# A change to a kernel

A Trainium2 kernel in raw Bass. Each change is traced through the code before it is run; then its result is given, and at the end why.

## The inputs

From the reference program:

~~~python
kernel_name = 'mk_adj_preln_d2_adj_512_d3a94c'
~~~

The reference program's inputs, by name, type and shape:

~~~text
x: float32 [128, 128, 512]
adj: bool [128, 128, 128]
L0_gnn_map_w: float32 [512, 512]
L0_gnn_map_b: float32 [512]
L0_gnn_q_w: float32 [512, 512]
L0_gnn_q_b: float32 [512]
L0_gnn_k_w: float32 [512, 512]
L0_gnn_k_b: float32 [512]
L0_gnn_gcn_map_w: float32 [512, 512]
L0_gnn_gcn_map_b: float32 [512]
L0_gnn_gcn_W: float32 [64, 64]
L1_gnn_Wq: float32 [512, 256]
L1_gnn_Wk: float32 [512, 256]
L1_gnn_Wv: float32 [512, 256]
L1_gnn_Wo: float32 [256, 512]
L1_gnn_bo: float32 [512]
~~~

## The kernel

This version passes the check below. Parts that the changes do not touch are left out, as marked.

~~~python
from contextlib import ExitStack
import numpy as np
import concourse.bass as bass
from concourse import mybir
from concourse.alu_op_type import AluOpType as ALU
ACT = mybir.ActivationFunctionType
AX_X = mybir.AxisListType.X
F32 = mybir.dt.float32
F32R = mybir.dt.float32r
BF16 = mybir.dt.bfloat16
F16 = mybir.dt.float16
I32 = mybir.dt.int32
U8 = mybir.dt.uint8
P = 128
B, D = 128, 512
KT = D // P
QUAD = 4
GROUPS = B // QUAD
DH = 64
H0, H1 = 8, 4
PAIRS0, PAIRS1 = H0 // 2, H1 // 2
INNER = H1 * DH
HB = 4
VW = DH + 2
# ... lines 25 to 28 left out
SCALE = DH ** -0.5
# ... lines 30 to 32 left out
FLOAT_MAX = 3.4028234e38
# ... lines 34 to 42 left out
def count(n):
    return BASE + n
# ... lines 45 to 66 left out
    link(tt(vh, v, minus_half, ALU.mult), plain=True)
# ... lines 68 to 77 left out
def layer_norm_factors(nc, pool, ln_chain, first, passed, st, consts):
# ... lines 79 to 82 left out
    link(tt(var, var, eps, ALU.add))
    rsqrt_steps(nc, link, rstd, var, vh, a, minus_half, three_halves)
    link(tt(nbias, mean, rstd, ALU.mult))
    link(tt(nbias, nbias, minus_one, ALU.mult))
def first_factors(nc, pool, bn_done, ln_chain, g, ln_st, consts, passed):
    pool.wait_ge(bn_done, count(2 * QUAD * (g + 1)))
# ... lines 89 to 99 stand in the diff
        ins = nc.gpsimd.memset(consts[:, n], value)
    ins.then_inc(sem, 1)
def rounds(eng, body, peeled=1):
# ... lines 103 to 106 left out
    for pair in range(pairs - peeled, pairs):
        last = pair == pairs - 1
        body(pair, 0, True, not last)
        body(pair, 1, not last, not last)
def split_products(pe, out, lhs_hi, lhs_lo, rhs_hi, rhs_lo, kts):
    last = None
    n = 0
    for kt in range(kts):
        for a, b in ((lhs_hi, rhs_hi), (lhs_hi, rhs_lo), (lhs_lo, rhs_hi)):
            last = pe.matmul(out, a(kt), b(kt), start=(n == 0), stop=(n == 3 * kts - 1))
# ... lines 117 to 123 left out
def layer0(nc, next_layer, next_weights, x, adj, map_w, map_wT, map_b, q_wT, q_b, k_wT, k_b, gmap_w, gmap_b, gcn_WT, x1):
    with ExitStack() as ctx:
        def sb(name, shape, dt=F32):
            return ctx.enter_context(nc.sbuf_tensor(name, shape, dt))
        def bank(name):
            return ctx.enter_context(nc.psum_tensor(name, [P, 512], F32))
        def sem(name):
            return ctx.enter_context(nc.semaphore(name))
        w_hi = {k: sb(f"w{k}_hi", [P, KT, D], F32R) for k in "qkmv"}
        w_lo = {k: sb(f"w{k}_lo", [P, KT, D], F32R) for k in "qkmv"}
        ident = next_layer["ident"]
        mb = sb("mb", [P, D])
        vb = sb("vb", [P, D])
        qb = sb("qb", [P, KT])
        kb = sb("kb", [P, KT])
# ... lines 139 to 145 stand in the diff
        gb_rows = qk[:, 5 * KT * D + P:5 * KT * D + P + KT * P].rearrange("p (k n) -> p k n", k=KT)
        hT_hi = sb("hT_hi", [P, KT, QUAD * P], F32R)
        hT_lo = sb("hT_lo", [P, KT, QUAD * P], F32R)
        xg = next_layer["xg"]
        h = sb("h", [P, 2, D])
        ln_st = next_layer["ln_st"]
        m_sb = sb("m_sb", [P, QUAD, D])
        bias_rows = m_sb[:, 0:2]
        sq = sb("sq", [P, D])
        norm_st = sb("norm_st", [P, 4, H0])
# ... lines 156 to 162 stand in the diff
        v_st = sb("v_st", [P, 4])
        v_scale = sb("v_scale", [P, 2])
# ... lines 165 to 167 left out
        mask = sb("mask", [P, 2, QUAD, P], BF16)
        bound = sb("bound", [P, 2, QUAD])
        negmax = sb("negmax", [P, 2, HB])
        zsum = sb("zsum", [P, 4, HB])
        probs = sb("probs", [P, HB, P])
        cprobs = sb("cprobs", [P, HB, P])
        cpT_hi = sb("cpT_hi", [P, HB, P], F16)
        cpT_lo = sb("cpT_lo", [P, HB, P], F16)
        epi_st = sb("epi_st", [P, 2, HB])
# ... lines 177 to 183 stand in the diff
        mapT_loaded, map_loaded, q_loaded, k_loaded, g_loaded = (sem(f"{n}_loaded") for n in ("mapT", "map", "q", "k", "g"))
        mask_loaded = [sem(f"mask_loaded{n}") for n in range(2)]
        xres_loaded = [sem(f"xres_loaded{n}") for n in range(2)]
# ... lines 187 to 200 stand in the diff
        v_bound, scale_chain, scale_done, sq_w_done = (sem(n) for n in ("v_bound", "scale_chain", "scale_done", "sq_w_done"))
        EPI_OPS = 4
# ... lines 203 to 262 left out
        def _(pool):
            for s in (*pool_sems, *o_stored, next_layer["ln_chain"]):
# ... lines 265 to 271 stand in the diff
            nc.gpsimd.memset(exponent[:], EXPONENT_BITS).then_inc(s_ident, 1)
            nc.gpsimd.memset(ones_col[:], 1.0)
            small_constants(nc, consts, s_ident)
            pool.wait_ge(s_ident, 4)
            def convert_mask(pair, par):
                t = 2 * pair + par
                pool.wait_ge(mask_loaded[par], 16 * (pair + 1))
                pool.wait_ge(negmax_done, count(2 * QUAD * (t - 1)) if not isinstance(t, int) or t else BASE)
# ... lines 280 to 296 left out
            def add_residual(t, j):
                pool.wait_ge(xres_loaded[j % 2], 16 * (2 * t + j // 2 + 1))
                pool.wait_ge(epi_chain, count(EPI_OPS * (8 * t + 2 * j + 2)))
                nc.gpsimd.tensor_tensor(o_sb[:, j % 2], o_sb[:, j % 2], xres[:, j % 2], ALU.add).then_inc(res_done, 1)
            first_factors(nc, pool, bn_done, ln_chain, 0, ln_st, consts, passed_pool)
            convert_mask(0, 0)
# ... lines 303 to 310 stand in the diff
            link(nc.gpsimd.tensor_scalar(bound2, bound2, 1e-30, None, ALU.max))
            rsqrt_steps(nc, link, y, bound2, half, tmp, consts[:, 0, 0:1], consts[:, 1, 0:1])
            first_factors(nc, pool, bn_done, ln_chain, 1, ln_st, consts, passed_pool)
# ... lines 314 to 335 left out
        def _(act):
            for s in act_sems:
                act.sem_inc(s, BASE)
            def relu(g, j):
                act.wait_ge(ln_chain, count(LN_OPS * (QUAD * g + j + 1)))
                act.wait_ge(th_ready, count(QUAD * g + j - 1))
                nc.scalar.activation(h[:, j % 2], xg[:, j], ACT.Relu, bias=ln_st[:, j, 11:12],
                                     scale=ln_st[:, j, 10:11]).then_inc(relu_done, 1)
            def hT_high(g, j):
                act.wait_ge(th_ready, count(QUAD * g + j + 1))
                nc.scalar.copy(hT_hi[:, :, j * P:(j + 1) * P],
                               ps_th[:].rearrange("p (k n) -> p k n", k=KT)).then_inc(hhi_done, 1)
            def q_copy(g, par, b):
                act.wait_ge(pj_ready, count(16 * g + 2 * b + 1))
# ... lines 350 to 357 stand in the diff
                nc.scalar.activation(sq[:], m_sb[:, j], ACT.Square).then_inc(sq_done, 1)
            def nT_copy(g, j):
                act.wait_ge(tn_ready, count(QUAD * g + j + 1))
                nc.scalar.activation(nT[:, j % 2, 0], ps_tn[:].rearrange("p (k n) -> p k n", k=KT), ACT.Copy,
                                     scale=F16_SCALE).then_inc(nT_done, 1)
            def v_high(g, par, j):
                act.wait_ge(v_done, count(QUAD * g + j + 1))
                dst = v_hi[:, vslot(par, j)].rearrange("p (h c) -> p h c", h=H0)[:, :, 0:DH]
                nc.scalar.copy(dst, v32[:].rearrange("p (h c) -> p h c", h=H0)).then_inc(vhi_done, 1)
            def exps(t, u, epilogues_behind=1):
                n = 8 * t + u
                act.wait_ge(negmax_done, count(n + 1))
                act.wait_ge(cp_done, count(n))
# ... lines 371 to 377 stand in the diff
                n = 8 * t + u
                act.wait_ge(pt_ready, count(n + 1))
                act.wait_ge(av_ready, count(n))
                nc.scalar.activation(cpT_hi[:], ps_pt[:].rearrange("p (h n) -> p h n", h=HB), ACT.Copy,
                                     scale=F16_SCALE).then_inc(cph_done, 1)
            for n, kind in enumerate(["q"] * KT + ["k"] * KT + ["v"] * KT):
# ... lines 384 to 387 left out
                nc.scalar.activation(w_hi[kind][:, n % KT, :], ps_pj[n % 2][:], ACT.Copy,
                                     scale=SCALE if kind == "q" else 1.0).then_inc(prep_hi, 1)
            act.wait_ge(mapT_loaded, 16)
            nc.scalar.copy(w_hi["m"][:], raw_mapT).then_inc(prep_hi, 1)
# ... lines 392 to 398 stand in the diff
            for j in range(QUAD):
                if j < 3:
# ... lines 401 to 449 left out
        def _(dve):
            for s in (*dve_sems, next_layer["bn_done"]):
                dve.sem_inc(s, BASE)
            nc.vector.memset(gb_rows, 0.0).then_inc(prep_zero, 1)
            def stats(g, j):
                dve.wait_ge(x_loaded, 16 * (g + 1))
                row_stats(nc, dve, xg[:, j], ln_st[:, j], bn_done, count(2 * (QUAD * g + j)), passed_dve)
            def hT_low(g, j):
                dve.wait_ge(hhi_done, count(QUAD * g + j + 1))
# ... lines 459 to 468 stand in the diff
            def v_copy(g, par, j):
                dve.wait_ge(pj_ready, count(16 * g + 8 + 2 * j + 2))
                dve.wait_ge(vlo_done, count(QUAD * g + j))
                nc.vector.scalar_tensor_tensor(v32[:], ps_pj[1][:], v_scale[:, 0:1], vb[:], ALU.mult,
                                               ALU.add).then_inc(v_done, 1)
            def head_sums(g, j):
                dve.wait_ge(sq_done, count(QUAD * g + j + 1))
                nc.vector.tensor_reduce(norm_st[:, 0], sq[:].rearrange("p (h c) -> p h c", h=H0), AX_X,
                                        ALU.add).then_inc(sum_done, 1)
            def normalise(g, j):
                heads = m_sb[:, j].rearrange("p (h c) -> p h c", h=H0)
# ... lines 480 to 492 stand in the diff
                dve.wait_ge(cp_done, count(8 * t + u))
                mask_scores(nc, dve, s_ready, count(8 * t + u + 1), passed_dve, probs, ps_s, mask[:, par, u // 2],
                            negmax[:, u % 2]).then_inc(negmax_done, 1)
# ... lines 496 to 505 stand in the diff
                                               cpT_hi[:], ALU.mult, ALU.subtract).then_inc(cpl_done, 1)
            def epilogue(t, u):
                n = 8 * t + u
                j, half = u // 2, u % 2
                first = count(EPI_OPS * n)
                av = ps_av[:].rearrange("p (h n) -> p h n", h=HB)
                den, rec = epi_st[:, 0], epi_st[:, 1]
                dve.wait_ge(av_ready, count(n + 1))
# ... lines 514 to 533 left out
            for n, kind in enumerate(["q"] * KT + ["k"] * KT + ["v"] * KT):
# ... lines 535 to 541 left out
                if n == KT:
                    dve.wait_ge(const_loaded, 16 * 7)
                    dve.wait_ge(prep_zero, 2)
                    for b in range(KT):
                        ins = nc.vector.tensor_scalar(gb_rows[:, b], gb_rows[:, b], bcols[:, 3, b:b + 1], None, ALU.add)
                    ins.then_inc(prep_bias, 1)
                    mapped_bias(bias_rows[:, 0], raw_q, 1)
                if n == KT + 1:
                    mapped_bias(bias_rows[:, 1], raw_k, 1 + KT)
            dve.wait_ge(prep_hi, 3 * KT + 1)
            for kt in range(KT):
# ... lines 553 to 577 stand in the diff
            nc.vector.tensor_tensor(v_scale[:, 0:1].bitcast(I32), v_st[:, 1:2].bitcast(I32), exponent[:],
                                    ALU.bitwise_and).then_inc(scale_done, 1)
            dve.wait_ge(scale_done, 2)
            nc.vector.reciprocal(v_scale[:, 1:2], v_scale[:, 0:1])
            nc.vector.tensor_scalar(vb[:], vb[:], v_scale[:, 0:1], None, ALU.mult).then_inc(scale_done, 1)
            dve.wait_ge(scale_done, 3)
            for j in range(QUAD):
# ... lines 585 to 587 left out
                if j < 3:
                    head_sums(0, j)
# ... lines 590 to 596 stand in the diff
                    select_similar(t, par, u)
                    if u > 0:
                        cpT_low(t, u - 1)
                    if u < 7:
                        row_max(t, par, u + 1)
                    if u < 2:
                        normalise(t, 2 + u)
# ... lines 604 to 610 stand in the diff
                        j = u - 2
                        dve.wait_ge(next_layer["x_loaded"][j], 16)
                        row_stats(nc, dve, xg[:, j], ln_st[:, j], next_layer["bn_done"], count(2 * j), passed_dve)
                cpT_low(t, 7)
                epilogue(t, 7)
            def body(pair, par, proj, ahead):
# ... lines 617 to 621 left out
                for u in range(8):
# ... lines 623 to 634 left out
                    if u == 0:
                        head_sums(t, 3)
# ... lines 637 to 647 stand in the diff
                        hT_low(t + 2, 3)
                    if u < 7 or proj:
# ... lines 650 to 653 left out
        def _(pe):
            for s in pe_sems:
                pe.sem_inc(s, BASE)
            def h_transpose(g, j):
                pe.wait_ge(relu_done, count(QUAD * g + j + 1))
                pe.wait_ge(hlo_done, count(QUAD * g + j))
                for kt in range(KT):
                    mm = nc.tensor.transpose(ps_th[:, kt * P:(kt + 1) * P], h[:, j % 2, kt * P:(kt + 1) * P], ident[:])
# ... lines 662 to 668 left out
            def by_channel(kind, b, out):
                cols = slice(b * P, (b + 1) * P)
                split_products(nc.tensor, out, lambda k: w_hi[kind][:, k, cols], lambda k: w_lo[kind][:, k, cols],
                               lambda k: hT_hi[:, k, :], lambda k: hT_lo[:, k, :], KT).then_inc(pj_ready, 1)
            def by_node(kind, j, out):
                cols = slice(j * P, (j + 1) * P)
                split_products(nc.tensor, out, lambda k: hT_hi[:, k, cols], lambda k: hT_lo[:, k, cols],
                               lambda k: w_hi[kind][:, k, :], lambda k: w_lo[kind][:, k, :], KT).then_inc(pj_ready, 1)
            def project_q(g, b):
                if b == 0:
                    pe.wait_ge(hlo_done, count(QUAD * g + QUAD))
                    pe.wait_ge(m_done, count(QUAD * g))
                else:
                    pe.wait_ge(q_done, count(QUAD * g + b))
                by_channel("q", b, ps_pj[0][:])
            def project_k(g, b):
# ... lines 685 to 692 stand in the diff
                    pe.wait_ge(q_done, count(QUAD * g + QUAD))
                else:
                    pe.wait_ge(m_done, count(QUAD * g + j))
# ... lines 696 to 703 stand in the diff
            def scores(t, par, u):
                n = 8 * t + u
                j, half = u // 2, u % 2
# ... lines 707 to 730 stand in the diff
                pe.wait_ge(cpl_done, count(n))
                for hh in range(HB):
                    mm = nc.tensor.transpose(ps_pt[:, hh * P:(hh + 1) * P], cprobs[:, hh], ident[:])
                mm.then_inc(pt_ready, 1)
            def weigh_values(t, par, u):
                n = 8 * t + u
                j, half = u // 2, u % 2
                pe.wait_ge(cpl_done, count(n + 1))
                pe.wait_ge(epi_chain, count(EPI_OPS * n))
                pe.wait_ge(vlo_done, count(QUAD * t + j + 1))
# ... lines 741 to 747 stand in the diff
            for n in range(3 * KT):
                if n < QUAD:
# ... lines 750 to 761 left out
                rows = slice((n % KT) * P, (n % KT + 1) * P)
                if n < 2 * KT:
                    rhs = raw_q if n < KT else raw_k
                    for mk in range(KT):
                        mm = nc.tensor.matmul(out[:], raw_map[:, mk, rows], rhs[:, mk, :], start=(mk == 0), stop=(mk == KT - 1))
                else:
                    for pr in range(PAIRS0):
                        mm = nc.tensor.matmul(out[:, pr * P:(pr + 1) * P], raw_g[:, pr, rows], gw_bd, start=True, stop=True)
                mm.then_inc(prep_mm, 1)
# ... lines 771 to 780 stand in the diff
                project_q(0, b)
                project_k(0, b)
                if b == 0:
                    pe.wait_ge(sq_w_done, 1)
                    for kt in range(KT):
                        mm = nc.tensor.matmul(ps_pt[:], ones[:], w_squares[:, kt, :], start=(kt == 0), stop=(kt == KT - 1))
                    mm.then_inc(prep_mm, 1)
            pe.wait_ge(prep_lo, 4 * KT)
# ... lines 789 to 834 left out
def layer1(nc, prepared, x1, adj, bo, out):
    with ExitStack() as ctx:
        def sb(name, shape, dt=F32):
            return ctx.enter_context(nc.sbuf_tensor("l1_" + name, shape, dt))
        def bank(name):
            return ctx.enter_context(nc.psum_tensor("l1_" + name, [P, 512], F32))
        def sem(name):
            return ctx.enter_context(nc.semaphore("l1_" + name))
        widths = {"q": (KT, INNER), "k": (KT, INNER), "v": (KT, INNER), "o": (PAIRS1, D)}
        w_hi = {k: sb(f"w{k}_hi", [P, *s], F32R) for k, s in widths.items()}
        w_lo = {k: sb(f"w{k}_lo", [P, *s], F32R) for k, s in widths.items()}
        raw = {k: dst for k, (dst, _) in zip("qkvo", prepared["weights"])}
# ... lines 847 to 853 stand in the diff
        xg = prepared["xg"]
        h = sb("h", [P, 2, D])
# ... lines 856 to 858 left out
        mask = sb("mask", [P, 2, QUAD, P], BF16)
        negmax = sb("negmax", [P, 2, HB])
        zsum = sb("zsum", [P, 2, HB])
        rec = sb("rec", [P, HB])
        probs = sb("probs", [P, HB, P])
        nprobs = sb("nprobs", [P, HB, P])
        npT = sb("npT", [P, HB, P])
        aT_hi = sb("aT_hi", [P, PAIRS1, P], F32R)
# ... lines 867 to 873 stand in the diff
        x_loaded, bn_done, ln_chain = prepared["x_loaded"], prepared["bn_done"], prepared["ln_chain"]
# ... lines 875 to 887 stand in the diff
        xrt = x1.rearrange("(g j) p d -> g j p d", j=QUAD)
        adjt = adj.rearrange("(g j) p d -> g p j d", j=QUAD)
        outt = out.rearrange("(g j) p d -> g j p d", j=QUAD)
        block = ctx.enter_context(nc.Block())
# ... lines 892 to 952 left out
        def _(act):
            for s in act_sems:
                act.sem_inc(s, BASE)
            def relu(g, j):
                act.wait_ge(ln_chain, count(LN_OPS * (QUAD * g + j + 1)))
                act.wait_ge(th_ready, count(QUAD * g + j - 1))
                nc.scalar.activation(h[:, j % 2], xg[:, j], ACT.Relu, bias=ln_st[:, j, 11:12],
                                     scale=ln_st[:, j, 10:11]).then_inc(relu_done, 1)
            def hT_high(g, par, j):
                act.wait_ge(th_ready, count(QUAD * g + j + 1))
                nc.scalar.copy(hT_hi[:, par, :, j * P:(j + 1) * P],
                               ps_th[:].rearrange("p (k n) -> p k n", k=KT)).then_inc(hhi_done, 1)
            def qk_copy(g, par, c):
                act.wait_ge(qk_ready, count(QUAD * g + c + 1))
# ... lines 967 to 973 stand in the diff
                act.wait_ge(np_done, count(n))
                for hh in range(HB):
                    last = nc.scalar.activation(probs[:, hh], probs[:, hh], ACT.Exp, bias=negmax[:, u % 2, hh:hh + 1], scale=-1.0,
                                                accum_out=zsum[:, u % 2, hh:hh + 1])
                last.then_inc(exp_done, 1)
            def npT_copy(t, u):
                n = QUAD * t + u
                act.wait_ge(pt_ready, count(n + 1))
# ... lines 982 to 1019 left out
        def _(dve):
            for s in dve_sems:
                dve.sem_inc(s, BASE)
            def stats(g, j):
                dve.wait_ge(x_loaded[j], 16 * (g + 1))
                row_stats(nc, dve, xg[:, j], ln_st[:, j], bn_done, count(2 * (QUAD * g + j)), passed_dve)
            def hT_low(g, par, j):
                dve.wait_ge(hhi_done, count(QUAD * g + j + 1))
# ... lines 1028 to 1036 stand in the diff
            def row_max(t, par, u):
                if u == 0:
                    dve.wait_ge(mask_ready, count(t + 1))
                dve.wait_ge(np_done, count(QUAD * t + u))
                mask_scores(nc, dve, s_ready, count(QUAD * t + u + 1), passed_dve, probs, ps_s, mask[:, par, u],
                            negmax[:, u % 2]).then_inc(negmax_done, 1)
# ... lines 1043 to 1055 left out
            def add_residual(t, u):
# ... lines 1057 to 1059 left out
                nc.vector.tensor_tensor(o_sb[:, u % 2], ps_o[:], xres[:, u % 2], ALU.add).then_inc(out_done, 1)
            for n, k in enumerate("qkvo"):
                dve.wait_ge(prep_hi, n + 1)
                nc.vector.scalar_tensor_tensor(w_lo[k][:], raw[k], SCALE if k == "q" else 1.0,
                                               w_hi[k][:].bitcast(F32), ALU.mult, ALU.subtract).then_inc(prep_lo, 1)
# ... lines 1065 to 1075 stand in the diff
                    stats(2, 0)
            row_max(0, 0, 0)
            stats(2, 1)
            normalise(0, 0)
            hT_low(2, 0, 0)
# ... lines 1081 to 1088 stand in the diff
                    if proj:
                        aT_low(t, u)
                    if u < QUAD - 1 or proj:
# ... lines 1092 to 1105 left out
        def _(pe):
            for s in pe_sems:
                pe.sem_inc(s, BASE)
            def h_transpose(g, j):
                pe.wait_ge(relu_done, count(QUAD * g + j + 1))
                pe.wait_ge(hlo_done, count(QUAD * g + j))
                for kt in range(KT):
                    mm = nc.tensor.transpose(ps_th[:, kt * P:(kt + 1) * P], h[:, j % 2, kt * P:(kt + 1) * P], ident[:])
                mm.then_inc(th_ready, 1)
            def project_qk(g, par, c):
# ... lines 1116 to 1123 stand in the diff
                cols = slice((c // 2) * P, (c // 2 + 1) * P)
                split_products(nc.tensor, ps_pj[0][:], lambda k: w_hi[kind][:, k, cols], lambda k: w_lo[kind][:, k, cols],
                               lambda k: hT_hi[:, par, k, :], lambda k: hT_lo[:, par, k, :], KT).then_inc(qk_ready, 1)
            def project_v(g, par, j):
                pe.wait_ge(hlo_done, count(QUAD * g + j + 1))
                pe.wait_ge(v_done, count(QUAD * g + j))
                cols = slice(j * P, (j + 1) * P)
                split_products(nc.tensor, ps_pj[1][:, 0:INNER], lambda k: hT_hi[:, par, k, cols], lambda k: hT_lo[:, par, k, cols],
                               lambda k: w_hi["v"][:, k, :], lambda k: w_lo["v"][:, k, :], KT).then_inc(vp_ready, 1)
            def scores(t, par, u):
                n = QUAD * t + u
# ... lines 1135 to 1146 stand in the diff
                pe.wait_ge(np_done, count(n + 1))
                pe.wait_ge(npT_done, count(n))
                for hh in range(HB):
                    mm = nc.tensor.transpose(ps_pt[:, hh * P:(hh + 1) * P], nprobs[:, hh], ident[:])
                mm.then_inc(pt_ready, 1)
            def weigh_values(t, par, u):
                n = QUAD * t + u
                pe.wait_ge(npT_done, count(n + 1))
                pe.wait_ge(alo_done, count(n))
                pe.wait_ge(v_done, count(n + 1))
# ... lines 1157 to 1163 stand in the diff
                pe.wait_ge(alo_done, count(n + 1))
                pe.wait_ge(out_done, count(n))
                split_products(nc.tensor, ps_o[:], lambda k: aT_hi[:, k, :], lambda k: aT_lo[:, k, :],
                               lambda k: w_hi["o"][:, k, :], lambda k: w_lo["o"][:, k, :], PAIRS1).then_inc(o_ready, 1)
            for j in range(QUAD):
                h_transpose(0, j)
            for c in range(QUAD):
                if c < 2:
                    pe.wait_ge(prep_lo, c + 1)
                project_qk(0, 0, c)
                if c == 0:
# ... lines 1175 to 1181 stand in the diff
            def body(pair, par, proj, ahead):
                t = 2 * pair + par
                for u in range(QUAD):
                    if proj:
                        project_qk(t + 1, 1 - par, u)
                    if not proj and u < QUAD - 1:
                        scores(t, par, u + 1)
# ... lines 1189 to 1194 left out
                    elif proj:
                        scores(t + 1, 1 - par, 0)
# ... lines 1197 to 1200 left out
            rounds(pe, body, peeled=2)
def build(nc, ap):
# ... lines 1203 to 1209 stand in the diff
            "weights": [(spaces[n].rearrange("p (k n) -> p k n", k=k), ctx.enter_context(nc.semaphore(f"l1_w{n}_loaded")))
                        for n, k in enumerate((KT, KT, KT, PAIRS1))],
            "ident": ctx.enter_context(nc.sbuf_tensor("ident", [P, P], F32)),
            "xg": ctx.enter_context(nc.sbuf_tensor("xg", [P, QUAD, D], F32)),
            "ln_st": ctx.enter_context(nc.sbuf_tensor("ln_st", [P, QUAD, 12], F32)),
            "x_loaded": [ctx.enter_context(nc.semaphore(f"l1_x_loaded{j}")) for j in range(QUAD)],
            "bn_done": ctx.enter_context(nc.semaphore("l1_bn_done")),
            "ln_chain": ctx.enter_context(nc.semaphore("l1_ln_chain")),
# ... lines 1218 to 1238 left out
~~~

## The check

Each version is built for the chip and then run in the instruction-level simulator with its race detector on. The run must end, and the outputs must be finite and agree with the reference within bounds. A version can fail by a data race, a semaphore race, a deadlock, NaN or inf, wrong values, a read of memory that it has not written, or a refusal by the build. The simulator fills memory that was never written with NaN and refuses most reads of bytes that still belong to an earlier tile. The race detector takes semaphore waits and drains, with what follows from them, as order. Queue order serves between TensorE's matmuls and transposes, except in the row-tile case below; on another engine it does not order a compute instruction's write after an earlier compute instruction's read, whatever the distance. It also counts as data races, when nothing orders them, two engines on one PSUM bank and 32-partition quadrant, reads included; two matmuls from different row tiles of one tiling mode into one bank and quadrant; and two Pool instructions in which different Q7 cores both read or both write the same 16 partitions, the cores being counted from each operand's start partition. A wait on an engine's compute instruction covers its earlier compute instructions. Most reads of SBUF or PSUM bytes last written under another tensor's name are refused, padding included.

## Change 1, to the kernel above

~~~diff
--- before.py
+++ after.py
@@ -89,11 +89,13 @@
     layer_norm_factors(nc, pool, ln_chain, count(LN_OPS * QUAD * g), passed, ln_st[:], consts)
     pool.wait_ge(ln_chain, count(LN_OPS * (QUAD * g + 1)))
     pool.sem_inc(ln_chain, LN_OPS * (QUAD - 1))
+def slot(hh):
+    return 2 * (hh % 2) + hh // 2
 def mask_scores(nc, dve, s_ready, n, passed, masked, scores, mask, negmax):
     wait_apart(dve, s_ready, n, passed)
-    for hh in range(HB):
-        last = nc.vector.tensor_tensor_reduce(masked[:, hh], scores[:, hh * P:(hh + 1) * P], mask, -1.0, FLOAT_MAX,
-                                              ALU.add, ALU.min, negmax[:, hh:hh + 1])
+    for i in range(HB):
+        last = nc.vector.tensor_tensor_reduce(masked[:, i], scores[:, i // 2, (i % 2) * P:(i % 2 + 1) * P], mask, -1.0,
+                                              FLOAT_MAX, ALU.add, ALU.min, negmax[:, i:i + 1])
     return last
 def small_constants(nc, consts, sem):
     for n, value in enumerate((-0.5, 1.5, LN_EPS, -1.0)):
@@ -139,7 +141,7 @@
         bcols = sb("bcols", [P, 4, KT])
         qk = next_layer["room"]
         q_sb = qk[:, 0:2 * KT * D].rearrange("p (g b n) -> p g b n", g=2, b=KT)
-        k_bd = qk[:, 2 * KT * D:].rearrange("p (g b s n) -> p g b s n", g=2, b=KT, s=2)
+        k_sb = qk[:, 2 * KT * D:4 * KT * D].rearrange("p (g b n) -> p g b n", g=2, b=KT)
         raw = [qk[:, n * KT * D:(n + 1) * KT * D].rearrange("p (k n) -> p k n", k=KT) for n in range(5)]
         raw_mapT, raw_map, raw_q, raw_k, raw_g = raw
         gw_bd = qk[:, 5 * KT * D:5 * KT * D + P]
@@ -156,7 +158,6 @@
         consts = sb("consts", [P, 4, H0])
         ones_col = sb("ones_col", [P, 1])
         nT = sb("nT", [P, 2, 2, KT, P], F16)
-        nT_bd = sb("nT_bd", [P, 2, 2, KT, 2, P], F16)
         v32 = sb("v32", [P, D])
         v_hi = sb("v_hi", [P, QUAD + 1, H0 * VW], F16)
         v_lo = sb("v_lo", [P, QUAD + 1, H0 * VW], F16)
@@ -177,7 +178,9 @@
         xres = sb("xres", [P, 2, D])
         o_sb = sb("o_sb", [P, 2, D])
         w_squares = o_sb[:].rearrange("p a n -> p (a n)").bitcast(BF16).rearrange("p (k n) -> p k n", k=KT)
-        ps_s, ps_c, ps_pt, ps_av = bank("ps_s"), bank("ps_c"), bank("ps_pt"), bank("ps_av")
+        ps_sc = ctx.enter_context(nc.psum_tensor("ps_sc", [P, 2, 512], F32))
+        ps_s, ps_c = ps_sc[:, :, 0:2 * P], ps_sc[:, :, 2 * P:]
+        ps_pt, ps_av = bank("ps_pt"), bank("ps_av")
         ps_pj = [bank("ps_pj0"), bank("ps_pj1")]
         ps_th, ps_tn = bank("ps_th"), bank("ps_tn")
         const_loaded, x_loaded = sem("const_loaded"), sem("x_loaded")
@@ -187,14 +190,14 @@
         o_stored = [sem(f"o_stored{n}") for n in range(2)]
         s_ident, prep_zero, prep_mm, prep_hi, prep_lo, prep_bias, prep_done = (
             sem(n) for n in ("s_ident", "prep_zero", "prep_mm", "prep_hi", "prep_lo", "prep_bias", "prep_done"))
-        th_ready, tn_ready, pj_ready, s_ready, c_ready, pt_ready, av_ready = pe_sems = [
-            sem(n) for n in ("th_ready", "tn_ready", "pj_ready", "s_ready", "c_ready", "pt_ready", "av_ready")]
-        relu_done, hhi_done, q_done, ka_done, sq_done, nT_done, exp_done, cph_done, vhi_done = act_sems = [
-            sem(n) for n in ("relu_done", "hhi_done", "q_done", "ka_done", "sq_done", "nT_done", "exp_done", "cph_done",
+        th_ready, tn_ready, pj_ready, s_ready, pt_ready, av_ready = pe_sems = [
+            sem(n) for n in ("th_ready", "tn_ready", "pj_ready", "s_ready", "pt_ready", "av_ready")]
+        relu_done, hhi_done, q_done, k_done, sq_done, nT_done, exp_done, cph_done, vhi_done = act_sems = [
+            sem(n) for n in ("relu_done", "hhi_done", "q_done", "k_done", "sq_done", "nT_done", "exp_done", "cph_done",
                              "vhi_done")]
-        bn_done, sum_done, n_done, epi_chain, hlo_done, kb_done, m_done, v_done, nlo_done, nbd_done, negmax_done, cp_done, cpl_done = dve_sems = [
-            sem(n) for n in ("bn_done", "sum_done", "n_done", "epi_chain", "hlo_done", "kb_done", "m_done", "v_done",
-                             "nlo_done", "nbd_done", "negmax_done", "cp_done", "cpl_done")]
+        bn_done, sum_done, n_done, epi_chain, hlo_done, m_done, v_done, nlo_done, negmax_done, cp_done, cpl_done = dve_sems = [
+            sem(n) for n in ("bn_done", "sum_done", "n_done", "epi_chain", "hlo_done", "m_done", "v_done",
+                             "nlo_done", "negmax_done", "cp_done", "cpl_done")]
         passed_dve, passed_sp, passed_pool = sem("passed_dve"), sem("passed_sp"), sem("passed_pool")
         mask_ready, res_done, ln_chain, norm_chain, vlo_done = pool_sems = [
             sem(n) for n in ("mask_ready", "res_done", "ln_chain", "norm_chain", "vlo_done")]
@@ -265,7 +268,6 @@
                 pool.sem_inc(s, BASE)
             nc.gpsimd.memset(gw_bd, 0.0).then_inc(prep_zero, 1)
             identity(nc, pool, ident[:], s_ident)
-            nc.gpsimd.memset(nT_bd[:], 0.0)
             nc.gpsimd.memset(v_hi[:], 1.0)
             nc.gpsimd.memset(v_lo[:], 0.0)
             nc.gpsimd.memset(ones[:], 1.0)
@@ -303,8 +305,6 @@
             pool.wait_ge(prep_mm, 3 * KT + 2)
             pool.wait_ge(prep_lo, 4 * KT)
             pool.wait_ge(mask_ready, count(1))
-            nc.gpsimd.memset(k_bd[DH:P, :, :, 0, :], 0.0).then_inc(prep_done, 1)
-            pool.wait_ge(prep_done, 2)
             wait_apart(pool, v_bound, 3, passed_pool)
             link = chained(pool, scale_chain, 0, SCALE_OPS, passed_pool)
             bound2, y, tmp, half = (v_st[:, n:n + 1] for n in range(4))
@@ -350,8 +350,7 @@
                 nc.scalar.activation(q_sb[:, par, b], ps_pj[0][:], ACT.Identity, bias=qb[:, b:b + 1]).then_inc(q_done, 1)
             def k_copy(g, par, b):
                 act.wait_ge(pj_ready, count(16 * g + 2 * b + 2))
-                nc.scalar.activation(k_bd[0:DH, par, b, 0], ps_pj[1][0:DH, :], ACT.Identity,
-                                     bias=kb[0:DH, b:b + 1]).then_inc(ka_done, 1)
+                nc.scalar.activation(k_sb[:, par, b], ps_pj[1][:], ACT.Identity, bias=kb[:, b:b + 1]).then_inc(k_done, 1)
             def square(g, j):
                 act.wait_ge(m_done, count(QUAD * g + j + 1))
                 act.wait_ge(sum_done, count(QUAD * g + j))
@@ -371,7 +370,8 @@
                 act.wait_ge(epi_chain, count(EPI_OPS * (n - epilogues_behind))
                             if not isinstance(n, int) or n else BASE)
                 for hh in range(HB):
-                    last = nc.scalar.activation(probs[:, hh], probs[:, hh], ACT.Exp, bias=negmax[:, u % 2, hh:hh + 1], scale=-1.0,
+                    i = slot(hh)
+                    last = nc.scalar.activation(probs[:, i], probs[:, i], ACT.Exp, bias=negmax[:, u % 2, i:i + 1], scale=-1.0,
                                                 accum_out=zsum[:, u % 4, hh:hh + 1])
                 last.then_inc(exp_done, 1)
             def cpT_high(t, u):
@@ -392,7 +392,7 @@
             act.wait_ge(prep_hi, 3 * KT)
             nc.scalar.activation(w_squares, w_hi["v"][:].bitcast(F32), ACT.Square).then_inc(sq_w_done, 1)
             act.wait_ge(prep_bias, BIAS_STEPS)
-            act.wait_ge(prep_done, 2)
+            act.wait_ge(prep_done, 1)
             for b in range(KT):
                 q_copy(0, 0, b)
                 k_copy(0, 0, b)
@@ -459,10 +459,6 @@
                 cols = slice(j * P, (j + 1) * P)
                 nc.vector.tensor_tensor(hT_lo[:, :, cols], ps_th[:].rearrange("p (k n) -> p k n", k=KT),
                                         hT_hi[:, :, cols].bitcast(F32), ALU.subtract).then_inc(hlo_done, 1)
-            def k_copy(g, par, b):
-                dve.wait_ge(pj_ready, count(16 * g + 2 * b + 2))
-                nc.vector.tensor_scalar(k_bd[DH:P, par, b, 1], ps_pj[1][DH:P, :], kb[DH:P, b:b + 1], None,
-                                        ALU.add).then_inc(kb_done, 1)
             def m_copy(g, j):
                 dve.wait_ge(pj_ready, count(16 * g + 8 + 2 * j + 1))
                 nc.vector.tensor_tensor(m_sb[:, j], ps_pj[0][:], mb[:], ALU.add).then_inc(m_done, 1)
@@ -480,13 +476,10 @@
                 dve.wait_ge(norm_chain, count(NORM_OPS * (QUAD * g + j + 1)))
                 nc.vector.tensor_tensor(heads, heads, norm_st[:, 1].unsqueeze(2).to_broadcast([P, H0, DH]),
                                         ALU.mult).then_inc(n_done, 1)
-            def nT_blocks(g, j):
+            def nT_low(g, j):
                 dve.wait_ge(nT_done, count(QUAD * g + j + 1))
                 nc.vector.scalar_tensor_tensor(nT[:, j % 2, 1], ps_tn[:].rearrange("p (k n) -> p k n", k=KT), F16_SCALE,
                                                nT[:, j % 2, 0], ALU.mult, ALU.subtract).then_inc(nlo_done, 1)
-                dve.wait_ge(nlo_done, count(QUAD * g + j + 1))
-                nc.vector.tensor_copy(nT_bd[0:DH, j % 2, :, :, 0], nT[0:DH, j % 2])
-                nc.vector.tensor_copy(nT_bd[DH:P, j % 2, :, :, 1], nT[DH:P, j % 2]).then_inc(nbd_done, 1)
             def row_max(t, par, u):
                 if u == 0:
                     dve.wait_ge(mask_ready, count(t + 1))
@@ -496,10 +489,10 @@
             def select_similar(t, par, u):
                 n, j = 8 * t + u, u // 2
                 dve.wait_ge(exp_done, count(n + 1))
-                dve.wait_ge(c_ready, count(n + 1))
                 dve.wait_ge(pt_ready, count(n))
-                nc.vector.scalar_tensor_tensor(cprobs[:], ps_c[:].rearrange("p (h n) -> p h n", h=HB),
-                                               bound[:, par, j:j + 1], probs[:], ALU.is_gt, ALU.mult).then_inc(cp_done, 1)
+                nc.vector.scalar_tensor_tensor(cprobs[:].rearrange("p (b h) n -> p b (h n)", b=2), ps_c,
+                                               bound[:, par, j:j + 1], probs[:].rearrange("p (b h) n -> p b (h n)", b=2),
+                                               ALU.is_gt, ALU.mult).then_inc(cp_done, 1)
             def cpT_low(t, u):
                 dve.wait_ge(cph_done, count(8 * t + u + 1))
                 nc.vector.scalar_tensor_tensor(cpT_lo[:], ps_pt[:].rearrange("p (h n) -> p h n", h=HB), F16_SCALE,
@@ -553,25 +546,22 @@
                 nc.vector.tensor_tensor(w_lo["m"][:, kt], raw_mapT[:, kt], w_hi["m"][:, kt].bitcast(F32),
                                         ALU.subtract).then_inc(prep_lo, 1)
             dve.wait_ge(prep_mm, 3 * KT + 2)
-            nc.vector.tensor_tensor(qb[:], ps_s[:, 0:KT], bcols[:, 1], ALU.add).then_inc(prep_bias, 1)
-            nc.vector.tensor_tensor(kb[:], ps_s[:, KT:2 * KT], bcols[:, 2], ALU.add).then_inc(prep_bias, 1)
+            nc.vector.tensor_tensor(qb[:], ps_s[:, 0, 0:KT], bcols[:, 1], ALU.add).then_inc(prep_bias, 1)
+            nc.vector.tensor_tensor(kb[:], ps_s[:, 0, KT:2 * KT], bcols[:, 2], ALU.add).then_inc(prep_bias, 1)
             dve.wait_ge(prep_bias, BIAS_STEPS - 2)
             nc.vector.tensor_scalar(qb[:], qb[:], SCALE, None, ALU.mult).then_inc(prep_bias, 1)
-            nc.vector.tensor_copy(vb[:], ps_c[:]).then_inc(prep_bias, 1)
+            nc.vector.tensor_copy(vb[:], ps_sc[:, 1]).then_inc(prep_bias, 1)
             dve.wait_ge(prep_bias, BIAS_STEPS)
             dve.wait_ge(prep_lo, 4 * KT)
-            nc.vector.memset(k_bd[0:DH, :, :, 1, :], 0.0).then_inc(prep_done, 1)
+            nc.vector.sem_inc(prep_done, 1)
             nc.vector.scalar_tensor_tensor(sq[:], vb[:], 4.0, vb[:], ALU.mult, ALU.mult).then_inc(v_bound, 1)
             dve.wait_ge(v_bound, 1)
             dve.wait_ge(prep_mm, 3 * KT + 3)
             nc.vector.scalar_tensor_tensor(sq[:], ps_pt[:], 4.0 * H_NORM2, sq[:], ALU.mult, ALU.add).then_inc(v_bound, 1)
             dve.wait_ge(v_bound, 2)
             nc.vector.tensor_reduce(v_st[:, 0:1], sq[:], AX_X, ALU.max).then_inc(v_bound, 1)
-            for b in range(KT):
-                k_copy(0, 0, b)
-                if b == 1:
-                    for j in range(QUAD):
-                        stats(1, j)
+            for j in range(QUAD):
+                stats(1, j)
             dve.wait_ge(scale_chain, SCALE_OPS)
             nc.vector.tensor_scalar(v_st[:, 1:2], v_st[:, 1:2], F16_SCALE, None, ALU.mult).then_inc(scale_done, 1)
             dve.wait_ge(scale_done, 1)
@@ -590,7 +580,7 @@
                 v_copy(0, 0, j)
                 hT_low(1, j)
                 if j == 2:
-                    nT_blocks(0, 0)
+                    nT_low(0, 0)
             row_max(0, 0, 0)
             def last_group(t, par):
                 for u in range(8):
@@ -604,7 +594,7 @@
                     if u == 0:
                         head_sums(t, 3)
                     if u in (1, 2, 4):
-                        nT_blocks(t, (1, 2, 4).index(u) + 1)
+                        nT_low(t, (1, 2, 4).index(u) + 1)
                     if u > 0:
                         epilogue(t, u - 1)
                     if 2 <= u < 2 + QUAD:
@@ -637,11 +627,9 @@
                     if proj and u in (5, 6, 7):
                         head_sums(t + 1, u - 5)
                     if u in (1, 3, 5):
-                        nT_blocks(t, (u + 1) // 2)
+                        nT_low(t, (u + 1) // 2)
                     if proj and u == 7:
-                        nT_blocks(t + 1, 0)
-                    if proj and u < KT:
-                        k_copy(t + 1, 1 - par, u)
+                        nT_low(t + 1, 0)
                     if proj and u >= 4:
                         v_copy(t + 1, 1 - par, u - 4)
                     if ahead and u == 7:
@@ -685,8 +673,7 @@
                 if b == 0:
                     pe.wait_ge(v_done, count(QUAD * g))
                 else:
-                    pe.wait_ge(ka_done, count(QUAD * g + b))
-                    pe.wait_ge(kb_done, count(QUAD * g + b))
+                    pe.wait_ge(k_done, count(QUAD * g + b))
                 by_channel("k", b, ps_pj[1][:])
             def project_m(g, j):
                 if j == 0:
@@ -696,8 +683,7 @@
                 by_node("m", j, ps_pj[0][:])
             def project_v(g, j):
                 if j == 0:
-                    pe.wait_ge(ka_done, count(QUAD * g + QUAD))
-                    pe.wait_ge(kb_done, count(QUAD * g + QUAD))
+                    pe.wait_ge(k_done, count(QUAD * g + QUAD))
                 else:
                     pe.wait_ge(v_done, count(QUAD * g + j))
                 by_node("v", j, ps_pj[1][:])
@@ -707,24 +693,25 @@
                 cols = slice(j * P, (j + 1) * P)
                 if u == 0:
                     pe.wait_ge(q_done, count(QUAD * t + QUAD))
-                    pe.wait_ge(ka_done, count(QUAD * t + QUAD))
-                    pe.wait_ge(kb_done, count(QUAD * t + QUAD))
+                    pe.wait_ge(k_done, count(QUAD * t + QUAD))
+                if half == 0:
+                    pe.wait_ge(nlo_done, count(QUAD * t + j + 1))
                 pe.wait_ge(negmax_done, count(n))
+                pe.wait_ge(cp_done, count(n))
                 for pl in range(2):
                     pr = 2 * half + pl
-                    mm = nc.tensor.matmul(ps_s[:, 2 * pl * P:2 * (pl + 1) * P].rearrange("p (h n) -> p h n", h=2), q_sb[:, par, pr, cols], k_bd[:, par, pr, :, cols],
-                                          start=True, stop=True)
-                mm.then_inc(s_ready, 1)
-                pe.wait_ge(cp_done, count(n))
-                if half == 0:
-                    pe.wait_ge(nbd_done, count(QUAD * t + j + 1))
+                    for b in range(2):
+                        rows = slice(DH * b, DH * b + DH)
+                        nc.tensor.matmul(ps_s[:, b, pl * P:(pl + 1) * P], q_sb[rows, par, pr, cols], k_sb[rows, par, pr, cols],
+                                         start=True, stop=True)
                 for pl in range(2):
                     pr = 2 * half + pl
                     for n, (x_part, y_part) in enumerate(((0, 0), (0, 1), (1, 0))):
-                        mm = nc.tensor.matmul(ps_c[:, 2 * pl * P:2 * (pl + 1) * P].rearrange("p (h n) -> p h n", h=2),
-                                              nT[:, j % 2, x_part, pr, :], nT_bd[:, j % 2, y_part, pr],
-                                              start=(n == 0), stop=(n == 2))
-                mm.then_inc(c_ready, 1)
+                        for b in range(2):
+                            rows = slice(DH * b, DH * b + DH)
+                            mm = nc.tensor.matmul(ps_c[:, b, pl * P:(pl + 1) * P], nT[rows, j % 2, x_part, pr, :],
+                                                  nT[rows, j % 2, y_part, pr, :], start=(n == 0), stop=(n == 2))
+                mm.then_inc(s_ready, 1)
             def prob_transpose(t, u):
                 n = 8 * t + u
                 pe.wait_ge(cp_done, count(n + 1))
@@ -741,7 +728,7 @@
                 for hh in range(HB):
                     hd = HB * half + hh
                     for n, (probs_part, v_part) in enumerate(((cpT_hi, v_hi), (cpT_hi, v_lo), (cpT_lo, v_hi))):
-                        mm = nc.tensor.matmul(ps_av[:, hh * P:hh * P + VW], probs_part[:, hh],
+                        mm = nc.tensor.matmul(ps_av[:, hh * P:hh * P + VW], probs_part[:, slot(hh)],
                                               v_part[:, vslot(par, j), hd * VW:(hd + 1) * VW], start=(n == 0), stop=(n == 2))
                 mm.then_inc(av_ready, 1)
             pe.wait_ge(s_ident, 4)
@@ -771,10 +758,10 @@
             pe.wait_ge(prep_bias, 1 + 2 * KT)
             for n in range(2 * KT):
                 cols = slice((n % KT) * P, (n % KT + 1) * P)
-                mm = nc.tensor.matmul(ps_s[:, n:n + 1], bias_rows[:, n // KT, cols], ones_col[:], start=True, stop=True)
+                mm = nc.tensor.matmul(ps_s[:, 0, n:n + 1], bias_rows[:, n // KT, cols], ones_col[:], start=True, stop=True)
             mm.then_inc(prep_mm, 1)
             for pr in range(PAIRS0):
-                mm = nc.tensor.matmul(ps_c[:, pr * P:(pr + 1) * P], gb_rows[:, pr, :], gw_bd, start=True, stop=True)
+                mm = nc.tensor.matmul(ps_sc[:, 1, pr * P:(pr + 1) * P], gb_rows[:, pr, :], gw_bd, start=True, stop=True)
             mm.then_inc(prep_mm, 1)
             pe.wait_ge(prep_lo, 3 * KT)
             for b in range(KT):
@@ -847,7 +834,7 @@
         ident = prepared["ident"]
         bo_rows = sb("bo_rows", [P, D])
         q_sb = sb("q_sb", [P, 2, PAIRS1, QUAD * P])
-        k_bd = sb("k_bd", [P, 2, PAIRS1, 2, QUAD * P])
+        k_sb = sb("k_sb", [P, 2, PAIRS1, QUAD * P])
         v_sb = sb("v_sb", [P, 2, QUAD, INNER])
         hT_hi = sb("hT_hi", [P, 2, KT, QUAD * P], F32R)
         hT_lo = sb("hT_lo", [P, 2, KT, QUAD * P], F32R)
@@ -867,7 +854,8 @@
         aT_lo = sb("aT_lo", [P, PAIRS1, P], F32R)
         xres = sb("xres", [P, 2, D])
         o_sb = sb("o_sb", [P, 2, D])
-        ps_s, ps_pt, ps_av, ps_o, ps_th = bank("ps_s"), bank("ps_pt"), bank("ps_av"), bank("ps_o"), bank("ps_th")
+        ps_s = ctx.enter_context(nc.psum_tensor("l1_ps_s", [P, 2, 512], F32))
+        ps_pt, ps_av, ps_o, ps_th = bank("ps_pt"), bank("ps_av"), bank("ps_o"), bank("ps_th")
         ps_pj = [bank("ps_pj0"), bank("ps_pj1")]
         raw_loaded = {k: loaded for k, (_, loaded) in zip("qkvo", prepared["weights"])}
         bo_loaded = sem("bo_loaded")
@@ -875,13 +863,13 @@
         mask_loaded = [sem(f"mask_loaded{n}") for n in range(2)]
         xres_loaded = [sem(f"xres_loaded{n}") for n in range(2)]
         o_stored = [sem(f"o_stored{n}") for n in range(2)]
-        s_consts, prep_hi, prep_lo, prep_zero = sem("s_consts"), sem("prep_hi"), sem("prep_lo"), sem("prep_zero")
+        s_consts, prep_hi, prep_lo = sem("s_consts"), sem("prep_hi"), sem("prep_lo")
         th_ready, qk_ready, vp_ready, s_ready, pt_ready, av_ready, o_ready = pe_sems = [
             sem(n) for n in ("th_ready", "qk_ready", "vp_ready", "s_ready", "pt_ready", "av_ready", "o_ready")]
-        relu_done, hhi_done, q_done, ka_done, exp_done, npT_done, ahi_done = act_sems = [
-            sem(n) for n in ("relu_done", "hhi_done", "q_done", "ka_done", "exp_done", "npT_done", "ahi_done")]
-        hlo_done, kb_done, v_done, negmax_done, rec_done, np_done, alo_done, out_done = dve_sems = [
-            sem(n) for n in ("hlo_done", "kb_done", "v_done", "negmax_done", "rec_done", "np_done", "alo_done", "out_done")]
+        relu_done, hhi_done, q_done, k_done, exp_done, npT_done, ahi_done = act_sems = [
+            sem(n) for n in ("relu_done", "hhi_done", "q_done", "k_done", "exp_done", "npT_done", "ahi_done")]
+        hlo_done, v_done, negmax_done, rec_done, np_done, alo_done, out_done = dve_sems = [
+            sem(n) for n in ("hlo_done", "v_done", "negmax_done", "rec_done", "np_done", "alo_done", "out_done")]
         passed_dve, passed_sp, passed_pool = sem("passed_dve"), sem("passed_sp"), sem("passed_pool")
         mask_ready, res_ready = pool_sems = [sem("mask_ready"), sem("res_ready")]
         xt = x1.rearrange("(g j) p d -> g j p d", j=QUAD)
@@ -967,7 +955,7 @@
                 if c % 2 == 0:
                     nc.scalar.copy(q_sb[:, par, c // 2], ps_pj[0][:]).then_inc(q_done, 1)
                 else:
-                    nc.scalar.copy(k_bd[0:DH, par, c // 2, 0], ps_pj[0][0:DH, :]).then_inc(ka_done, 1)
+                    nc.scalar.copy(k_sb[:, par, c // 2], ps_pj[0][:]).then_inc(k_done, 1)
             def exps(t, u):
                 n = QUAD * t + u
                 act.wait_ge(negmax_done, count(n + 1))
@@ -1028,9 +1016,6 @@
                 cols = slice(j * P, (j + 1) * P)
                 nc.vector.tensor_tensor(hT_lo[:, par, :, cols], ps_th[:].rearrange("p (k n) -> p k n", k=KT),
                                         hT_hi[:, par, :, cols].bitcast(F32), ALU.subtract).then_inc(hlo_done, 1)
-            def k_copy(g, par, c):
-                dve.wait_ge(qk_ready, count(QUAD * g + c + 1))
-                nc.vector.tensor_copy(k_bd[DH:P, par, c // 2, 1], ps_pj[0][DH:P, :]).then_inc(kb_done, 1)
             def v_copy(g, par, j):
                 dve.wait_ge(vp_ready, count(QUAD * g + j + 1))
                 nc.vector.tensor_copy(v_sb[:, par, j], ps_pj[1][:, 0:INNER]).then_inc(v_done, 1)
@@ -1065,11 +1050,7 @@
                 hT_low(0, 0, n)
             for j in range(QUAD):
                 stats(1, j)
-            nc.vector.memset(k_bd[0:DH, :, :, 1], 0.0)
-            nc.vector.memset(k_bd[DH:P, :, :, 0], 0.0).then_inc(prep_zero, 2)
             for j in range(QUAD):
-                if j % 2:
-                    k_copy(0, 0, j)
                 v_copy(0, 0, j)
                 hT_low(1, 1, j)
                 if j == 2:
@@ -1081,8 +1062,6 @@
             def body(pair, par, proj, ahead):
                 t = 2 * pair + par
                 for u in range(QUAD):
-                    if proj and u % 2:
-                        k_copy(t + 1, 1 - par, u)
                     if proj:
                         v_copy(t + 1, 1 - par, u)
                     following = (t + (u + 1) // QUAD, (u + 1) % QUAD)
@@ -1116,8 +1095,7 @@
                 if c == 0:
                     pe.wait_ge(hlo_done, count(QUAD * g + QUAD))
                 if c % 2 == 0:
-                    pe.wait_ge(ka_done, count(2 * g + c // 2))
-                    pe.wait_ge(kb_done, count(2 * g + c // 2))
+                    pe.wait_ge(k_done, count(2 * g + c // 2))
                 else:
                     pe.wait_ge(q_done, count(2 * g + c // 2 + 1))
                 kind = "qk"[c % 2]
@@ -1135,12 +1113,13 @@
                 cols = slice(u * P, (u + 1) * P)
                 if u == 0:
                     pe.wait_ge(q_done, count(2 * t + 2))
-                    pe.wait_ge(ka_done, count(2 * t + 2))
-                    pe.wait_ge(kb_done, count(2 * t + 2))
+                    pe.wait_ge(k_done, count(2 * t + 2))
                 pe.wait_ge(negmax_done, count(n))
                 for pr in range(PAIRS1):
-                    mm = nc.tensor.matmul(ps_s[:, 2 * pr * P:2 * (pr + 1) * P].rearrange("p (h n) -> p h n", h=2), q_sb[:, par, pr, cols], k_bd[:, par, pr, :, cols],
-                                          start=True, stop=True)
+                    for b in range(2):
+                        rows = slice(DH * b, DH * b + DH)
+                        mm = nc.tensor.matmul(ps_s[:, b, pr * P:(pr + 1) * P], q_sb[rows, par, pr, cols], k_sb[rows, par, pr, cols],
+                                              start=True, stop=True)
                 mm.then_inc(s_ready, 1)
             def prob_transpose(t, u):
                 n = QUAD * t + u
@@ -1157,7 +1136,7 @@
                 for hh in range(HB):
                     rows = slice(DH * (hh % 2), DH * (hh % 2) + DH)
                     mm = nc.tensor.matmul(ps_av[rows, (hh // 2) * P:(hh // 2 + 1) * P],
-                                          v_sb[:, par, u, hh * DH:(hh + 1) * DH], npT[:, hh], start=True, stop=True)
+                                          v_sb[:, par, u, hh * DH:(hh + 1) * DH], npT[:, slot(hh)], start=True, stop=True)
                 mm.then_inc(av_ready, 1)
             def project_out(t, u):
                 n = QUAD * t + u
@@ -1175,7 +1154,6 @@
                     pe.wait_ge(prep_lo, 3)
                 project_v(0, 0, c)
                 h_transpose(1, c)
-            pe.wait_ge(prep_zero, 2)
             scores(0, 0, 0)
             h_transpose(2, 0)
             pe.wait_ge(prep_lo, 4)
@@ -1203,7 +1181,7 @@
     x1 = nc.dram_tensor("x1_scratch", (B, P, D), F32, kind="Internal").ap()
     with ExitStack() as ctx:
         room = ctx.enter_context(nc.sbuf_tensor("room", [P, 2 * KT * D + 2 * KT * 2 * D], F32))
-        keys = 2 * KT * D
+        keys = 4 * KT * D
         spaces = [room[:, keys + n * KT * INNER:keys + (n + 1) * KT * INNER] for n in range(4)]
         prepared = {
             "room": room,
~~~

### Trace

1. Hunks in order.
 - `slot(hh)` and `mask_scores`: reads `scores[:, i // 2, (i % 2) * P:...]`.
 - `k_bd` becomes `k_sb`, floats 4096 to 8192 of `room`; `nT_bd` is removed.
 - `ps_sc` is [P, 2, 512], two banks; `ps_s` is columns 0:256 of both, `ps_c` columns 256:512 of both.
 - `c_ready`, `ka_done`, `kb_done` and `nbd_done` are removed, `k_done` is added.
 - Pool loses two memsets, one of which incremented `prep_done`; ACT `k_copy` writes all 128 partitions.
 - `exps` uses `slot`; the ACT wait on `prep_done` becomes 1.
 - DVE loses `k_copy` and the block copies; `nT_low` remains; `select_similar` reads the strided `ps_c`.
 - The bias reads move to `ps_s[:, 0]` and `ps_sc[:, 1]`; `prep_done` now comes from a `sem_inc`.
 - PE `scores` uses 64-row operands, waits for everything at the top, and has one increment, `s_ready`.
 - `weigh_values` uses `slot`; the bias matmuls are retargeted.
 - Layer 1 gets the same treatment for `k_sb` and `ps_s`, with `prep_zero` removed.
 - `keys` becomes 4 * KT * D.

2. Head order. In `scores`, pair `pl`, half `b` is head 2*pl + b and lands in `ps_s[:, b, pl * P:...]`. `mask_scores` stores index i from bank i // 2, column block i % 2, so i = 2b + pl. `slot` gives: hh=0 to 0, hh=1 to 2, hh=2 to 1, hh=3 to 3. This is 2b + pl. `exps` reads probs and negmax at i and writes zsum at hh; `weigh_values` takes `probs_part[:, slot(hh)]`. In layer 1 exps, zsum stays in slot order alongside probs, and `npT[:, slot(hh)]` undoes it at the end. The line that divides by zsum there is left out. The printed mappings agree.

3. Banks and row tiles. Do rows 0:64 and 64:128 ever write one bank? The b=0 matmuls take rows 0:64 and write `ps_s[:, 0]` and `ps_c[:, 0]`, bank 0; b=1 writes bank 1 only. The Trainium skill's PSUM page makes different row tiles in one bank a collision, and none occurs here. Both operands of each matmul start on the same partition, 0 or 64. Bank count: layer 0 has 2+2+2+2 = 8, layer 1 has 2 + 4 + 2 = 8.

4. Accumulation flags. For one `pl` and one b, n = 0, 1, 2 run with start only at n=0; the other b sits between them in the other bank. The pl=1 start clears bits only after the pl=0 group has ended. The finished `ps_s` data is not touched, since only bits are cleared. Closed.

5. Engine against engine on `ps_sc`. DVE reads `ps_s` in row_max and `ps_c` in select_similar. PE now waits `negmax_done` count(n) and `cp_done` count(n) before its first write of unit n. Does select_similar still follow the c products without `c_ready`? It waits `exp_done` n+1, exps waits `negmax_done` n+1, row_max waits `s_ready` n+1, and that increment sits on the last c matmul. Ordered.

6. `room`. raw_q and raw_k are floats 4096 to 8192, now `k_sb`. ACT writes them after `prep_done` 1, which DVE raises after waits on `prep_mm` 3*KT+2, `prep_bias` BIAS_STEPS and `prep_lo` 4*KT; these cover the PE and DVE readers. The `sem_inc` is a sequencer operation, but its preceding waits carry the order. The weight spaces take 8192 + 4*1024 = 12288, exactly the size of `room`. Their load waits are left out, and after preparation no printed access uses that region.

7. Waits of the merged `scores`. Before, `s_ready` was raised before the wait on `nbd_done`; now `pe.wait_ge(nlo_done, count(QUAD * t + j + 1))` comes first for half 0. So row_max of an even unit now depends on nT_low of its j. Is each nT_low earlier on DVE than that row_max? In the start code, `nT_low(0, 0)` is issued at j == 2 and `row_max(0, 0, 0)` follows. Fine.

8. In `body`, `nT_low(t, (u + 1) // 2)` is issued at u = 1, 3, 5 and `nT_low(t + 1, 0)` at 7. The row_max call of this body is in left-out lines, so its place against these is open.

9. `last_group` is printed without a gap from select_similar to nT_low. Trip u=0: select_similar(0), row_max(1), normalise(2), head_sums(3). Unit 1 has half 1, so it needs no new nlo. Trip u=1: `select_similar(t, par, 1)`, `cpT_low(t, 0)`, then `row_max(t, par, 2)`, normalise(3), and only after these `nT_low(t, 1)`, since (1, 2, 4).index(1) + 1 = 1.

10. Numbers for t = 31. row_max(2) waits `s_ready` count(251). That increment is on the last matmul of scores(31, 2), where j = 1, half = 0, and PE waits `nlo_done` count(126). The only increments of `nlo_done` above BASE are in nT_low. Up to here there were 4*31 from earlier groups and one from `nT_low(t + 1, 0)` at u = 7 of the previous body: 125. The 126th is `nT_low(31, 1)`, behind row_max(2) on the same in-order DVE queue. DVE waits for PE and PE waits for DVE.

11. Could another order save it? The waits block their own queues, so PE cannot skip to the matmuls and DVE cannot skip to nT_low. In the old code the same DVE order worked because `mm.then_inc(s_ready, 1)` stood before the `nbd_done` wait. Later trips: nT_low(2) at u=2 precedes row_max(4) at u=3, and nT_low(3) at u=4 precedes row_max(6) at u=5. Only unit 2 is caught. The call of `last_group` is in left-out lines; it is the only printed DVE code that prepares layer 1's `bn_done` for group 0, so it runs for the final group.

12. Layer 1. `scores` has no nT wait, so its single product set keeps the old dependence. `prep_zero` and its wait go together. `project_qk` waits `k_done` count(2g + c // 2) for even c, which ACT supplies. Closed.

13. Weighing. Head order, banks, flags and `room` hold in the printed lines. The DVE and PE cycle at unit 2 of the last group of layer 0 does not depend on timing, and no race or wrong value was found that is met before it. The forecast is a hang: DVE at `s_ready`, PE at `nlo_done`.

Verdict before the run: it deadlocks (chance of passing: 4 in 100).

### Result

The version deadlocked.

~~~text
DeadlockException: Deadlock detected!
simulate(): machine quiescent with 6 timeline(s) still parked — deadlock:
  Core 0: DVE waits for PE, PE waits for DVE.
  The program has branches, so an instruction said to be still to come may never run.
  Core 0: DVE is stuck at I-4188 (EventSemaphore, just before kernel.py:97): s_ready (Sem133) is 252 and must be >= 253. PE I-6654 (Matmult, kernel.py:712) would add 1, but comes 16 instructions after I-6638, where PE is stuck; 5 more instructions would add to it.
  Core 0: PE is stuck at I-6638 (EventSemaphore, just before kernel.py:705): nlo_done (Sem152) is 127 and must be >= 128. DVE I-4196 (TensorScalarPtr, kernel.py:481) would add 1, but comes 10 instructions after I-4188, where DVE is stuck; 2 more instructions would add to it.
  Core 0: SP is stuck at I-270 (EventSemaphore, just before kernel.py:261): res_done (Sem160) is 126 and must be >= 127. PL I-2007 (TensorTensor, kernel.py:302) would add 1, but PL is stuck at it; 3 more instructions would add to it.
  Core 0: PL is stuck at I-2007 (TensorTensor, kernel.py:302): epi_chain (Sem148) is 994 and must be >= 1002. DVE I-4198 (TensorScalarPtr, kernel.py:507) would add 1, but comes 11 instructions after I-4188, where DVE is stuck; 31 more instructions would add to it.
  Core 0: ACT is stuck at I-2855 (EventSemaphore, just before kernel.py:374): negmax_done (Sem153) is 252 and must be >= 253. DVE I-11613 (ISA, kernel.py:97) would add 1, but comes 8 instructions after I-4188, where DVE is stuck; 5 more instructions would add to it.
~~~

## Trying a fix

Step 10 found this fault. With a BASE of 2, DVE's `s_ready` 253 is its count(251) and PE's `nlo_done` 128 its count(126). The repair tried here puts `nT_low(31, 1)` before `row_max(31, 2)`; an earlier `s_ready` alone, with no further wait on PE, would let DVE reads meet PE writes in shared banks.

~~~diff
--- before.py
+++ after.py
@@ -588,4 +588,6 @@
                     if u > 0:
                         cpT_low(t, u - 1)
+                    if u == 1:
+                        nT_low(t, 1)
                     if u < 7:
                         row_max(t, par, u + 1)
@@ -594,6 +596,6 @@
                     if u == 0:
                         head_sums(t, 3)
-                    if u in (1, 2, 4):
-                        nT_low(t, (1, 2, 4).index(u) + 1)
+                    if u in (2, 4):
+                        nT_low(t, u // 2 + 1)
                     if u > 0:
                         epilogue(t, u - 1)
~~~

The 126th `nlo_done` increment now precedes the wait for `s_ready` count(251), and every j still gets one `nT_low`. PE must already transpose j = 1 before `scores(31, 2)`. The risk is ACT, whose final order is left out: `nT_copy(31, 1)` behind `exps(31, 2)` would deadlock again. Earlier groups got through, so their ACT order fits, and the last is likely the same. Faults after unit 2, or in layer 1, may still be hidden. Chance of passing: 80 in 100.

The patched version passed the check.

The pass confirms that `nT_low(t, 1)` ahead of `row_max` for unit 2 cures the deadlock, and that ACT's order, a guess at left-out lines in the forecast, allows it; the patched version was not run on a chip. It adds no order beyond what the merged `scores` already demands and keeps the whole change. A place ahead of `cpT_low(t, u - 1)` is another candidate in the printed code, untried.

## Why change 1 failed

Each queue stops at its own unmet wait, so an increment that another engine needs may not stand behind a wait that this other engine can meet only after that increment. The rule comes from the code and the deadlock message. Before the change, `mm.then_inc(s_ready, 1)` for the scores stood ahead of the `nbd_done` wait, so the same DVE order was safe. A chip would hang too (not run): the Trainium skill on debugging hangs names unsatisfiable semaphore waits as a cause.

The trace in hindsight. The forecast of a hang was right. Steps 9 and 10 decided it, and both hold. Steps 8 and 11 rested partly on left-out lines, the `row_max` call of `body` and the call of `last_group`. The message places the stop at t = 31, so `body` got past its own waits up to there; the pass of a patch that touches only `last_group` settles that `last_group` runs there. The pass of the patched version agrees with the closings on head order, `ps_sc` banks, flags and `room` in the simulator, and no second fault appeared behind the deadlock.

To carry over. When two matmul results are merged under one semaphore increment, every wait of the later one now gates readers of the earlier one. In each schedule variant, the peeled last group included, check that the instruction feeding that wait does not stand behind the reader, either in the same queue or through waits of other engines.
